# A change to a kernel

A Trainium2 kernel in Tile. Each change is traced through the code before it is run; then its result is given, and at the end why.

## The inputs

From the reference program:

~~~python
kernel_name = 'mk_conv_seq_d2_conv_nchw128_360a70'
~~~

The reference program's inputs, by name, type and shape:

~~~text
x: float32 [32, 128, 56, 56]
L0_conv_dw_kernel: float32 [128, 1, 7, 7]
L0_conv_dw_bias: float32 [128]
L0_conv_ln_gamma: float32 [128]
L0_conv_ln_beta: float32 [128]
L0_conv_Wg: float32 [128, 8]
L0_conv_bg: float32 [8]
L0_conv_W1: float32 [8, 128, 512]
L0_conv_b1: float32 [8, 512]
L0_conv_W2: float32 [8, 512, 128]
L0_conv_b2: float32 [8, 128]
L0_conv_layer_scale: float32 [128, 1, 1]
L1_conv_conv_w: float32 [64, 128, 3, 3]
L1_conv_bn1_g: float32 [64]
L1_conv_bn1_b: float32 [64]
L1_conv_bn1_m: float32 [64]
L1_conv_bn1_v: float32 [64]
L1_conv_cg1_w: float32 [4, 64, 1, 1]
L1_conv_cg1_b: float32 [4]
L1_conv_cgbn_g: float32 [4]
L1_conv_cgbn_b: float32 [4]
L1_conv_cgbn_m: float32 [4]
L1_conv_cgbn_v: float32 [4]
L1_conv_cg2_w: float32 [64, 4, 1, 1]
L1_conv_cg2_b: float32 [64]
L1_conv_tau: float32 [8, 1, 1]
~~~

## The kernel

This version passes the check below. Parts that the changes do not touch are left out, as marked.

~~~python
from contextlib import ExitStack
import concourse.bass as bass
import concourse.tile as tile
from concourse import mybir
from concourse._compat import with_exitstack
F32 = mybir.dt.float32
I32 = mybir.dt.int32
AF = mybir.ActivationFunctionType
ALU = mybir.AluOpType
AX = mybir.AxisListType
PSUM = bass.MemoryType.PSUM
DRAM = bass.MemoryType.DRAM
C = 128
H = W = 56
RP = 59
XL = 62 * RP + 6
NQ = H * RP
INT0 = 3 * RP + 3
NT = H // 2
E = 8
FF = 512
DD = 64
KF = 29
NPIX = H * W
P8 = 8
NB = H // P8
NP = NB * NB
NCB = NB + 1
PK = P8 * (P8 + 6)
CB = 8
BIG = 1.0e30
def interior(ap, h0, nh):
    at = INT0 + h0 * RP
    return ap[:, at : at + nh * RP].rearrange("p (h w) -> p h w", w=RP)[:, :, 0:W]
def rowbc(ap, n):
    return ap.rearrange("(o c) -> o c", o=1).broadcast_to([n, ap.shape[0]])
@with_exitstack
def conv_seq_kernel(ctx: ExitStack, tc: tile.TileContext, t: dict, out: bass.AP, dbg: dict):
    nc = tc.nc
    NI = t["xp"].shape[0]
    HI = NI // 2
    J = HI * NP
    cap = int(1.25 * (NI * NPIX) / E)
    NSLOT = E * cap
    assert NI % 4 == 0 and cap % 4 == 0
    const = ctx.enter_context(tc.tile_pool(name="const", bufs=1))
    route = ctx.enter_context(tc.tile_pool(name="route", bufs=1))
    route2 = ctx.enter_context(tc.tile_pool(name="route2", bufs=1))
    dram = ctx.enter_context(tc.tile_pool(name="dram", bufs=1, space=DRAM))
    banks = tc.tile_pool(name="psum", bufs=8, space=PSUM)
    psum = banks.__enter__()
    def bank(name):
        return psum.tile([128, 512], F32, tag="bank", name=name)
    def load(pool, name, shape, src, eng=None):
        s = pool.tile(shape, F32, name=name, tag=name)
        (eng or nc.sync).dma_start(out=s, in_=src)
        return s
    ident = load(const, "ident", [128, 128], t["ident"])
    ones = const.tile([128, 128], F32, name="ones")
    nc.vector.memset(ones, 1.0)
    eps6 = const.tile([128, 1], F32, name="eps6")
    nc.vector.memset(eps6, 1.0e-6)
    xf = dram.tile([J * 128, C], F32, name="xf")
    yf = dram.tile([NSLOT + 1, C], F32, name="yf")
    xfv = xf.rearrange("(j p) c -> p j c", p=128)
    gates = [route.tile([128, J], F32, name=f"gate{r}") for r in (1, 2)]
    rkey = tc.tile_pool(name="rkey", bufs=1)
    rk = rkey.__enter__()
    key = rk.tile([128, E, J], F32, name="key")
    firsts = [rk.tile([128, J], F32, name=f"first{r}") for r in (1, 2)]
    TG = 2 * NP
    with tc.tile_pool(name="a1", bufs=1) as a1, tc.tile_pool(name="a2", bufs=2) as a2, tc.tile_pool(
        name="a3", bufs=3
    ) as a3, tc.tile_pool(name="a4", bufs=4) as a4:
        dwbB = load(a1, "dwbB", [128, C], rowbc(t["dw_bias"], 128))
        gB = load(a1, "gB", [128, C], rowbc(t["ln_gamma"], 128))
        bB = load(a1, "bB", [128, C], rowbc(t["ln_beta"], 128))
        wg = load(a1, "wg", [C, 32], t["Wg"])
        bgB = load(a1, "bgB", [128, E], rowbc(t["bg"], 128))
        revi = load(a1, "revi", [128, E], rowbc(t["revi"], 128))
        def conv(g, c0, y):
            xt = a3.tile([PK, CB, 4 * NCB * NB], F32, name="xt")
            nc.sync.dma_start(out=xt, in_=t["x8"][g, c0 // CB])
            wt = a3.tile([PK, CB, 2, P8 * P8], F32, name="wt")
            nc.sync.dma_start(out=wt, in_=t["wt"][c0 // CB])
            xv = xt.rearrange("k c (h n q) -> k c h n q", h=2, n=2)
            for c4 in range(0, CB, 4):
                ps = bank("psa")
                for c in range(4):
                    for b in range(2):
                        for h in range(2):
                            nc.tensor.matmul(
                                ps[h * 64 : (h + 1) * 64, c * TG : (c + 1) * TG],
                                lhsT=wt[:, c4 + c, b, :],
                                rhs=xv[:, c4 + c, h, :, b * NB : b * NB + NP],
                                start=(b == 0),
                                stop=(b == 1),
                            )
                cs = slice(c0 + c4, c0 + c4 + 4)
                nc.vector.tensor_tensor(
                    out=y[:, :, cs],
                    in0=ps[:, : 4 * TG].rearrange("p (c t) -> p t c", c=4),
                    in1=dwbB[:, cs].unsqueeze(1).broadcast_to([128, TG, 4]),
                    op=ALU.add,
                )
        def block(g, y, lg, t0, n):
            yb = y[:, t0 : t0 + n, :]
            sd = a4.tile([128, n], F32, name="sd", tag="sd")
            nb = a4.tile([128, n], F32, name="nb", tag="nb")
            made = {}
            def stats():
                st = a2.tile([128, n, 6], F32, name="st", tag="st")
                for i in range(n):
                    nc.vector.bn_stats(out=st[:, i, :], in_=y[:, t0 + i, :])
                me, mo, qe, qo = (st[:, :, i] for i in (1, 4, 2, 5))
                df = a2.tile([128, n], F32, name="df", tag="df")
                nc.vector.tensor_tensor(out=df, in0=me, in1=mo, op=ALU.subtract)
                nc.vector.tensor_tensor(out=nb, in0=me, in1=mo, op=ALU.add)
                nc.vector.tensor_tensor(out=sd, in0=qe, in1=qo, op=ALU.add)
                nc.vector.scalar_tensor_tensor(
                    out=df, in0=df, scalar=C / 4.0, in1=df, op0=ALU.mult, op1=ALU.mult
                )
                nc.vector.tensor_tensor(out=sd, in0=sd, in1=df, op=ALU.add)
                nc.scalar.activation(sd, sd, AF.Sqrt, scale=1.0 / C, bias=eps6)
                nc.vector.reciprocal(sd, sd)
                nc.vector.scalar_tensor_tensor(
                    out=nb, in0=nb, scalar=-0.5, in1=sd, op0=ALU.mult, op1=ALU.mult
                )
            def norm():
                for i in range(n):
                    yi = y[:, t0 + i, :]
                    nc.scalar.activation(
                        yi, yi, AF.Identity, scale=sd[:, i : i + 1], bias=nb[:, i : i + 1]
                    )
                for w, op in ((gB, ALU.mult), (bB, ALU.add)):
                    nc.vector.tensor_tensor(
                        out=yb, in0=yb, in1=w.unsqueeze(1).broadcast_to([128, n, C]), op=op
                    )
                nc.scalar.dma_start(out=xfv[:, g * TG + t0 : g * TG + t0 + n, :], in_=yb)
            def across():
                made["yT"] = []
                for i0 in range(0, n, 4):
                    ni = min(4, n - i0)
                    pt = bank("pyt")
                    for i in range(ni):
                        nc.tensor.transpose(pt[:, i * 128 : (i + 1) * 128], y[:, t0 + i0 + i, :], ident)
                    yT = a4.tile([C, 512], F32, name="yT")
                    nc.scalar.copy(yT[:, : ni * 128], pt[:, : ni * 128])
                    made["yT"].append(yT)
            if n == 16:
                def logits():
                    pq = bank("plq")
                    for k in range(4):
                        nc.tensor.matmul(
                            pq[32 * k : 32 * (k + 1), :],
                            lhsT=wg,
                            rhs=made["yT"][k],
                            start=True,
                            stop=True,
                            tile_position=(0, 32 * k),
                        )
                    lq = made["lq"] = a2.tile([128, 512], F32, name="lq")
                    nc.scalar.copy(lq, pq)
                def back():
                    pl = bank("pl")
                    for i in range(4):
                        nc.tensor.transpose(
                            pl[:, i * 128 : (i + 1) * 128], made["lq"][:, i * 128 : (i + 1) * 128], ident
                        )
                    nc.vector.tensor_tensor(
                        out=lg[:, t0 : t0 + n, :].rearrange("p (k i) e -> p i k e", i=4),
                        in0=pl.rearrange("p (i k e) -> p i k e", i=4, k=4)[:, :, :, :E],
                        in1=bgB.unsqueeze(1).unsqueeze(1).broadcast_to([128, 4, 4, E]),
                        op=ALU.add,
                    )
            else:
                def logits():
                    pl = made["pl"] = bank("pl")
                    for i in range(n):
                        nc.tensor.matmul(
                            pl[:, i * E : (i + 1) * E],
                            lhsT=made["yT"][i // 4][:, i % 4 * 128 : (i % 4 + 1) * 128],
                            rhs=wg[:, :E],
                            start=True,
                            stop=True,
                        )
                def back():
                    nc.vector.tensor_tensor(
                        out=lg[:, t0 : t0 + n, :],
                        in0=made["pl"][:, : n * E].rearrange("p (t e) -> p t e", e=E),
                        in1=bgB.unsqueeze(1).broadcast_to([128, n, E]),
                        op=ALU.add,
                    )
            return [stats, norm, across, logits, back]
        def choose(g, lg):
            cut = slice(g * TG, (g + 1) * TG)
            bE = [128, TG, E]
            tops, hots = [], []
            cand = a1.tile(bE, F32, name="cand", tag="cand")
            for r in range(2):
                top = a2.tile([128, TG], F32, name=f"top{r}", tag=f"top{r}")
                first = firsts[r][:, cut]
                hot = a1.tile(bE, F32, name=f"hot{r}", tag=f"hot{r}")
                nc.vector.tensor_reduce(out=top, in_=lg, axis=AX.X, op=ALU.max)
                nc.vector.tensor_tensor(
                    out=cand, in0=lg, in1=top.unsqueeze(2).broadcast_to(bE), op=ALU.is_equal
                )
                nc.vector.tensor_tensor(
                    out=cand, in0=cand, in1=revi.unsqueeze(1).broadcast_to(bE), op=ALU.mult
                )
                nc.vector.tensor_reduce(out=first, in_=cand, axis=AX.X, op=ALU.max)
                nc.vector.tensor_tensor(
                    out=hot, in0=cand, in1=first.unsqueeze(2).broadcast_to(bE), op=ALU.is_equal
                )
                if r == 0:
                    nc.vector.scalar_tensor_tensor(
                        out=lg.rearrange("p t e -> p (t e)"),
                        in0=hot.rearrange("p t e -> p (t e)"),
                        scalar=-BIG,
                        in1=lg.rearrange("p t e -> p (t e)"),
                        op0=ALU.mult,
                        op1=ALU.add,
                    )
                tops.append(top)
                hots.append(hot)
            m1, e1 = tops
            w1, w2 = gates[0][:, cut], gates[1][:, cut]
            nc.vector.tensor_tensor(out=e1, in0=e1, in1=m1, op=ALU.subtract)
            nc.scalar.activation(e1, e1, AF.Exp)
            nc.vector.tensor_scalar(out=e1, in0=e1, scalar1=1.0, scalar2=None, op0=ALU.min)
            nc.vector.tensor_scalar(out=m1, in0=e1, scalar1=1.0, scalar2=None, op0=ALU.add)
            nc.vector.reciprocal(m1, m1)
            nc.vector.tensor_scalar(out=w1, in0=m1, scalar1=0.5, scalar2=1.0, op0=ALU.max, op1=ALU.min)
            nc.vector.tensor_tensor(out=w2, in0=e1, in1=w1, op=ALU.mult)
            hot = hots[0]
            nc.vector.tensor_tensor(out=hot, in0=hot, in1=hots[1], op=ALU.add)
            nc.vector.tensor_tensor(
                out=key[:, :, cut].rearrange("p e t -> p t e"),
                in0=hot,
                in1=w1.unsqueeze(2).broadcast_to(bE),
                op=ALU.mult,
            )
        NS = C // CB
        sizes = [16] * (TG // 16) + ([TG % 16] if TG % 16 else [])
        def plan(g, y):
            lg = a2.tile([128, TG, E], F32, name="lg")
            at = {}
            t0 = 0
            for b, n in enumerate(sizes):
                for i, phase in enumerate(block(g, y, lg, t0, n)):
                    at.setdefault(b * 3 // 2 + i, []).append(phase)
                t0 += n
            last = max(at)
            at[last + 1] = [lambda: choose(g, lg)]
            return at
        behind = {}
        for g in range(HI // 2):
            y = a2.tile([128, TG, C], F32, name="y")
            for k in range(NS):
                conv(g, k * CB, y)
# ... lines 261 to 270 left out
    psum_c = tc.tile_pool(name="psum_c", bufs=6, space=PSUM)
    psum = psum_c.__enter__()
    psum_r = tc.tile_pool(name="psum_r", bufs=2, space=PSUM)
    psumr = psum_r.__enter__()
    def rbank(name):
        return psumr.tile([128, 512], F32, tag="rbank", name=name)
    slot1 = route2.tile([128, J], I32, name="slot1")
    slot2 = route2.tile([128, J], I32, name="slot2")
    WV = 128 + J
    U = -(-WV // 128)
    NC = -(-cap // 128)
    I16 = mybir.dt.int16
    with tc.tile_pool(name="b1", bufs=1) as b1, tc.tile_pool(name="b2", bufs=2) as b2, tc.tile_pool(
        name="c1", bufs=1
    ) as c1, tc.tile_pool(name="c2", bufs=2) as c2, tc.tile_pool(name="c4", bufs=4) as c4:
# ... lines 286 to 292 left out
        W2 = c1.tile([C, E, FF // C, C], F32, name="W2")
        for e in range(E):
            nc.sync.dma_start(out=W2[:, e], in_=t["W2"][e].rearrange("(k p) c -> p k c", p=C))
        b1t = load(c1, "b1t", [C, E, FF // C], t["b1"].rearrange("(e k) p -> p e k", e=E))
        b2t = load(c1, "b2t", [128, E * C], rowbc(t["b2"].rearrange("e c -> (e c)"), 128))
        lsB = load(c1, "lsB", [C, C], rowbc(t["layer_scale"], C))
        nc.vector.tensor_tensor(
            out=W2.rearrange("p e k c -> p (e k) c"),
            in0=W2.rearrange("p e k c -> p (e k) c"),
            in1=lsB.unsqueeze(1).broadcast_to([C, E * FF // C, C]),
            op=ALU.mult,
        )
        b2v = b2t.rearrange("p (e c) -> p e c", e=E)
        nc.vector.tensor_tensor(out=b2v, in0=b2v, in1=lsB.unsqueeze(1).broadcast_to([128, E, C]), op=ALU.mult)
        zrow = c1.tile([1, C], F32, name="zrow")
        nc.vector.memset(zrow, 0.0)
        nc.sync.dma_start(out=yf[NSLOT : NSLOT + 1, :], in_=zrow)
        blocks = b1.tile([128, U, NC], F32, name="blocks")
        for u in range(U):
            nc.vector.tensor_scalar(
                out=blocks[:, u, :], in0=iota[:, :NC], scalar1=float(-u), scalar2=None, op0=ALU.add
            )
        token = b1.tile([128, WV], F32, name="token")
# ... lines 316 to 319 left out
        def count(op, thr, cnt, name):
            part = b2.tile([128, E], F32, name="part", tag="part")
            for e in range(E):
                junk = b2.tile([128, J], F32, name="junk", tag="junk")
# ... lines 324 to 332 left out
            pn = rbank(name)
            nc.tensor.matmul(pn[:, :E], lhsT=ones, rhs=part, start=True, stop=True)
            nc.vector.tensor_copy(cnt, pn[:, :E])
        thr = b1.tile([128, E], F32, name="thr")
        nc.vector.memset(thr, 0.5)
        for k in range(1, 25):
            step = 2.0 ** -k
            trial = b2.tile([128, E], F32, name="trial")
            cnt = b2.tile([128, E], F32, name="cnt")
            nc.vector.tensor_scalar(out=trial, in0=thr, scalar1=step, scalar2=None, op0=ALU.add)
            count(ALU.is_ge, trial, cnt, "pcnt")
            nc.vector.tensor_scalar(
                out=cnt, in0=cnt, scalar1=float(cap), scalar2=step, op0=ALU.is_ge, op1=ALU.mult
            )
            nc.vector.tensor_tensor(out=thr, in0=thr, in1=cnt, op=ALU.add)
        room = b1.tile([128, E], F32, name="room")
        count(ALU.is_gt, thr, room, "pgt")
        nc.vector.tensor_scalar(out=room, in0=room, scalar1=-1.0, scalar2=float(cap), op0=ALU.mult, op1=ALU.add)
        HJ = J // 2
        NQB = J // NB
        onesj = b1.tile([128, J], F32, name="onesj")
        nc.vector.memset(onesj, 1.0)
        s1f = b1.tile([128, J], F32, name="s1f")
        s2f = b1.tile([128, J], F32, name="s2f")
        nc.vector.memset(s1f, float(NSLOT))
        nc.vector.memset(s2f, float(NSLOT))
        def listing(e, ids):
            tie = b2.tile([128, J], F32, name="tie")
            keep = b2.tile([128, J], F32, name="keep")
            incl = b2.tile([128, J], F32, name="incl")
            rank = b2.tile([128, J], F32, name="rank")
            rows = b2.tile([128, NQB], F32, name="rows")
            base = b2.tile([128, NQB], F32, name="base")
            total = b2.tile([128, 1], F32, name="total")
            bank_ = {}
            steps = []
            def masks():
                nc.vector.tensor_scalar(
                    out=tie, in0=key[:, e, :], scalar1=thr[:, e : e + 1], scalar2=None, op0=ALU.is_equal
                )
                nc.vector.tensor_scalar(
                    out=keep, in0=key[:, e, :], scalar1=thr[:, e : e + 1], scalar2=None, op0=ALU.is_gt
                )
            steps.append(masks)
            def along(h):
                cut = slice(h * HJ, (h + 1) * HJ)
                bank_["t"], bank_["u"] = rbank("prt"), rbank("pru")
                nc.tensor.matmul(bank_["t"][:, :HJ], lhsT=m_row, rhs=tie[:, cut], start=True, stop=True)
                nc.tensor.matmul(bank_["u"][:, :HJ], lhsT=m_col, rhs=tie[:, cut], start=True, stop=True)
            def along2(h):
                cut = slice(h * HJ, (h + 1) * HJ)
                nc.vector.tensor_tensor_scan(
                    out=incl[:, cut],
                    data0=reset[:, cut],
                    data1=bank_["t"][:, :HJ],
                    initial=0.0,
# ... lines 389 to 391 left out
                nc.vector.tensor_tensor(
                    out=rank[:, cut], in0=bank_["u"][:, :HJ], in1=incl[:, cut], op=ALU.add
                )
            for h in range(2):
                steps.append(lambda h=h: along(h))
                steps.append(lambda h=h: along2(h))
            def sums():
                nc.vector.tensor_copy(rows, incl.rearrange("p (q c) -> p q c", c=NB)[:, :, NB - 1])
                nc.vector.tensor_reduce(out=total, in_=rows, axis=AX.X, op=ALU.add)
            def rowsums():
                pb = bank_["b"] = rbank("prb")
                nc.tensor.matmul(pb[:, :NQB], lhsT=m_block, rhs=rows, start=True, stop=True)
                nc.tensor.matmul(pb[:, 128 : 128 + NQB], lhsT=m_below, rhs=rows, start=True, stop=True)
                nc.tensor.matmul(pb[:, 256:257], lhsT=m_half, rhs=total, start=True, stop=True)
            def ranks():
                pb = bank_["b"]
                nc.vector.tensor_copy(total, pb[:, 256:257])
                nc.vector.tensor_tensor_scan(
                    out=base, data0=onesj[:, :NQB], data1=pb[:, :NQB], initial=total, op0=ALU.mult, op1=ALU.add
                )
                nc.vector.tensor_tensor(out=base, in0=pb[:, 128 : 128 + NQB], in1=base, op=ALU.add)
                rv = rank.rearrange("p (q c) -> p q c", c=NB)
                nc.vector.tensor_tensor(
                    out=rv, in0=rv, in1=base.unsqueeze(2).broadcast_to([128, NQB, NB]), op=ALU.add
                )
            def kept():
                nc.vector.scalar_tensor_tensor(
                    out=tie, in0=rank, scalar=room[:, e : e + 1], in1=tie, op0=ALU.is_lt, op1=ALU.mult
                )
                nc.vector.tensor_tensor(out=keep, in0=keep, in1=tie, op=ALU.add)
            def before():
                nc.vector.tensor_tensor_scan(
                    out=incl, data0=onesj, data1=keep, initial=0.0, op0=ALU.mult, op1=ALU.add
                )
            start = b2.tile([128, 4], F32, name="start")
            start_i = b2.tile([128, 1], I32, name="start_i")
            def starts():
                pb = bank_["s"] = rbank("pst")
                nc.tensor.matmul(pb[:, :1], lhsT=below, rhs=incl[:, J - 1 : J], start=True, stop=True)
            def starts2():
                pb = bank_["s"]
                nc.vector.tensor_scalar(
                    out=start[:, 0:1], in0=pb[:, :1], scalar1=float(e * cap - NSLOT), scalar2=None, op0=ALU.add
                )
                nc.vector.tensor_copy(start_i, pb[:, :1])
# ... lines 437 to 445 left out
            v = [b2.tile([128, WV], I16, name=f"v{i}") for i in range(2)]
            mv = b2.tile([128, WV], I16, name="mv")
            bit = b2.tile([128, WV], I16, name="bit")
            def shifts():
                nc.vector.memset(v[0][:, :128], 0.0)
                nc.vector.tensor_tensor(out=incl, in0=incl, in1=keep, op=ALU.subtract)
                nc.vector.tensor_tensor(out=rank, in0=iota[:, :J], in1=incl, op=ALU.subtract)
                nc.vector.scalar_tensor_tensor(
                    out=v[0][:, 128:], in0=rank, scalar=start[:, 2:3], in1=keep, op0=ALU.add, op1=ALU.mult
                )
            steps += [sums, rowsums, ranks, kept, before, starts, starts2, shifts]
            def move(k):
                a, b = v[k % 2], v[1 - k % 2]
                d = 1 << k
                nc.vector.tensor_single_scalar(bit, a, d, op=ALU.bitwise_and)
                nc.vector.tensor_scalar(out=bit, in0=bit, scalar1=0.0, scalar2=None, op0=ALU.is_gt)
                nc.vector.tensor_tensor(out=mv, in0=a, in1=bit, op=ALU.mult)
                nc.vector.tensor_tensor(out=b, in0=a, in1=mv, op=ALU.subtract)
                nc.vector.tensor_tensor(
                    out=b[:, : WV - d], in0=b[:, : WV - d], in1=mv[:, d:], op=ALU.add
                )
# ... lines 467 to 469 left out
            val = b2.tile([128, U * 128], F32, name="val")
            hot = b2.tile([128, U, NC], F32, name="hot")
            def values():
                a = v[nbit % 2]
                vl = val[:, :WV]
                nc.vector.scalar_tensor_tensor(
                    out=vl, in0=a, scalar=128.0, in1=token, op0=ALU.mult, op1=ALU.add
                )
                nc.vector.scalar_tensor_tensor(out=vl, in0=a, scalar=0.0, in1=vl, op0=ALU.is_gt, op1=ALU.mult)
                if WV < U * 128:
                    nc.vector.memset(val[:, WV:], 0.0)
                nc.vector.tensor_scalar(
                    out=hot, in0=blocks, scalar1=start[:, 3:4], scalar2=None, op0=ALU.is_equal
                )
            def collect():
                pi = bank_["i"] = rbank("pid")
                for u in range(U):
                    nc.tensor.matmul(
                        pi[:, :NC],
                        lhsT=val[:, u * 128 : (u + 1) * 128],
                        rhs=hot[:, u, :],
                        start=(u == 0),
                        stop=(u == U - 1),
                    )
            def done():
                nc.vector.tensor_copy(ids, bank_["i"][:, :NC])
            steps += [values, collect, done]
            def slots(r, s):
                if r == 0:
                    nc.vector.scalar_tensor_tensor(
                        out=incl, in0=incl, scalar=start[:, 0:1], in1=keep, op0=ALU.add, op1=ALU.mult
                    )
                nc.vector.scalar_tensor_tensor(
                    out=tie, in0=firsts[r], scalar=float(E - e), in1=incl, op0=ALU.is_equal, op1=ALU.mult
                )
                nc.vector.tensor_tensor(out=s, in0=s, in1=tie, op=ALU.add)
            late = [lambda: slots(0, s1f), lambda: slots(1, s2f)]
            return steps, late
        def fetch(e, ids, c0):
            ns = min(512, cap - c0 * 128)
            xg = c4.tile([128, 4, C], F32, name="xg")
            xT = c2.tile([C, 512], F32, name="xT")
            pt = bank("pxt")
            for q in range(-(-ns // 128)):
                n = min(128, ns - q * 128)
                nc.gpsimd.indirect_dma_start(
                    out=xg[:n, q, :],
                    out_offset=None,
                    in_=xf,
                    in_offset=bass.IndirectOffsetOnAxis(ap=ids[:n, c0 + q : c0 + q + 1], axis=0),
                )
                nc.tensor.transpose(pt[:, q * 128 : q * 128 + n], xg[:n, q, :], ident[:n, :n])
            nc.vector.tensor_copy(xT[:, :ns], pt[:, :ns])
            return ns, xT
        def spans(ns):
            full = ns // 128
            return ([(128, slice(0, full))] if full else []) + (
                [(ns % 128, slice(full, full + 1))] if ns % 128 else []
            )
        def expert(e, c0, ns, xT):
            hT = c2.tile([C, FF // C, 512], F32, name="hT")
            for f in range(FF // C):
                ph = bank("ph")
                nc.tensor.matmul(
                    ph[:, :ns], lhsT=W1[:, e, f * C : (f + 1) * C], rhs=xT[:, :ns], start=True, stop=True
                )
                nc.scalar.activation(hT[:, f, :ns], ph[:, :ns], AF.Gelu, bias=b1t[:, e, f : f + 1])
            py = bank("py")
            for q in range(-(-ns // 128)):
                n = min(128, ns - q * 128)
                for f in range(FF // C):
                    nc.tensor.matmul(
                        py[:n, q * C : (q + 1) * C],
                        lhsT=hT[:, f, q * 128 : q * 128 + n],
                        rhs=W2[:, e, f, :],
                        start=(f == 0),
                        stop=(f == FF // C - 1),
                    )
            yo = c4.tile([128, 4, C], F32, name="yo")
            row0 = e * cap + c0 * 128
            for n, q in spans(ns):
                nq = q.stop - q.start
                nc.vector.tensor_tensor(
                    out=yo[:n, q],
                    in0=py[:n, q.start * C : q.stop * C].rearrange("p (q c) -> p q c", c=C),
                    in1=b2v[:n, e : e + 1, :].broadcast_to([n, nq, C]),
                    op=ALU.add,
                )
                at = row0 + q.start * 128
                nc.sync.dma_start(
                    out=yf[at : at + nq * n, :].rearrange("(q p) c -> p q c", p=n), in_=yo[:n, q]
                )
        def idtile():
            return b2.tile([128, NC], I32, name="ids")
        ids = idtile()
        steps, late = listing(0, ids)
        for s in steps:
            s()
        chunks = list(range(0, NC, 4))
        now = fetch(0, ids, 0)
        for e in range(E):
            todo = late
            if e + 1 < E:
                ids2 = idtile()
                steps, late = listing(e + 1, ids2)
                todo = todo + steps
            per = -(-len(todo) // (len(chunks) - 1))
            for i, c0 in enumerate(chunks):
                if i + 1 < len(chunks):
                    then = fetch(e, ids, chunks[i + 1])
                elif e + 1 < E:
                    then = fetch(e + 1, ids2, 0)
                expert(e, c0, *now)
                now = then
                for s in todo[:per]:
                    s()
                todo = todo[per:]
            if e + 1 < E:
                ids = ids2
        nc.vector.tensor_copy(slot1, s1f)
        nc.vector.tensor_copy(slot2, s2f)
    psum_r.__exit__(None, None, None)
    psum_c.__exit__(None, None, None)
    rkey.__exit__(None, None, None)
    d1 = ctx.enter_context(tc.tile_pool(name="d1", bufs=1))
    d2 = ctx.enter_context(tc.tile_pool(name="d2", bufs=2))
    d4 = ctx.enter_context(tc.tile_pool(name="d4", bufs=4))
    psum = ctx.enter_context(tc.tile_pool(name="psum_d", bufs=7, space=PSUM))
    psum1 = ctx.enter_context(tc.tile_pool(name="psum_g", bufs=1, space=PSUM))
    eps5 = d1.tile([128, 1], F32, name="eps5")
    nc.vector.memset(eps5, 1.0e-5)
    def batchnorm(name, n):
        p = load(d1, name, [n, 5], t[name])
        scale = d1.tile([n, 1], F32, name=name + "_scale")
        shift = d1.tile([n, 1], F32, name=name + "_shift")
        nc.scalar.activation(scale, p[:, 0:1], AF.Sqrt, bias=eps5[:n])
        nc.vector.reciprocal(scale, scale)
        nc.vector.tensor_tensor(out=scale, in0=scale, in1=p[:, 1:2], op=ALU.mult)
        nc.vector.tensor_tensor(out=shift, in0=p[:, 4:5], in1=p[:, 3:4], op=ALU.subtract)
        nc.vector.tensor_tensor(out=shift, in0=shift, in1=scale, op=ALU.mult)
        nc.vector.tensor_tensor(out=shift, in0=shift, in1=p[:, 2:3], op=ALU.add)
        return scale, shift
    cw = load(d1, "cw", [C, 9, DD], t["conv_w"])
    bsc, bsh = batchnorm("bn1", 128)
    g1 = load(d1, "g1", [128, 8], t["cg1"])
    g2 = load(d1, "g2", [8, 128], t["cg2"])
    g2b = load(d1, "g2b", [128, 1], t["cg2_b"])
    gsc, gbi = batchnorm("cgbn", 8)
    tau = load(d1, "tau", [128, 1], t["tau"])
    neg = load(d1, "neg", [128, 128], t["neg"])
    meanw = load(d1, "meanw", [128, 128], t["meanw"])
    rw = load(d1, "rw", [2 * W, 4 * KF], t["rw"])
    rh = load(d1, "rh", [2 * H, 4 * KF], t["rh"])
    ih = load(d1, "ih", [4 * KF, 2 * H], t["ih"])
    iw = load(d1, "iw", [4 * KF, 2 * W], t["iw"])
    def layer1_input(pr):
        xps = []
        for i in range(2):
            xp = d4.tile([C, XL], F32, name="xp")
            nc.sync.dma_start(out=xp, in_=t["xp"][pr + i * HI])
            xps.append(xp)
        def step(rb):
            j0 = pr * NP + rb * NB
            xs = d2.tile([128, NB, C], F32, name="xs")
            nc.sync.dma_start(out=xs, in_=xfv[:, j0 : j0 + NB, :])
            for s, gate in zip((slot1, slot2), gates):
                y = d4.tile([128, NB, C], F32, name="y")
                for m in range(NB):
                    nc.gpsimd.indirect_dma_start(
                        out=y[:, m, :],
                        out_offset=None,
                        in_=yf,
                        in_offset=bass.IndirectOffsetOnAxis(ap=s[:, j0 + m : j0 + m + 1], axis=0),
                    )
                nc.vector.tensor_tensor(
                    out=y,
                    in0=y,
                    in1=gate[:, j0 : j0 + NB].unsqueeze(2).broadcast_to([128, NB, C]),
                    op=ALU.mult,
                )
                nc.vector.tensor_tensor(out=xs, in0=xs, in1=y, op=ALU.add)
            for m0 in range(0, NB, 4):
                nm = min(4, NB - m0)
                pt = bank("pxs")
                for m in range(nm):
                    nc.tensor.transpose(pt[:, m * 128 : (m + 1) * 128], xs[:, m0 + m, :], ident)
                pv = pt[:, : nm * 128].rearrange("p (m i r s) -> p i r m s", m=nm, i=2, r=P8)
                for i in range(2):
                    px = interior(xps[i], rb * P8, P8)[:, :, m0 * P8 : (m0 + nm) * P8]
                    px = px.rearrange("p r (m s) -> p r m s", m=nm)
                    nc.vector.tensor_tensor(out=px, in0=px, in1=pv[:, i], op=ALU.add)
        return xps, [lambda rb=rb: step(rb) for rb in range(NB)]
    following = layer1_input(0)
    def ahead():
        if following[1]:
            following[1].pop(0)()
    while following[1]:
        ahead()
    def across(src, n, to, copy):
        for i0 in range(0, n, 4):
            ni = min(4, n - i0)
            pt = bank("pt")
            for i in range(ni):
                s = src(i0 + i)
                m = to.shape[0]
                nc.tensor.transpose(pt[:m, i * 128 : (i + 1) * 128], s, ident)
            copy(
                to[:, i0 : i0 + ni, :].rearrange("p i c -> p (i c)"),
                pt[: to.shape[0], : ni * 128],
            )
            yield i0
    def along(frm, i0, n, by, to, copy):
        ni = min(4, n - i0)
        M = by.shape[1]
        pm = bank("pm")
        for i in range(ni):
            nc.tensor.matmul(
                pm[:, i * M : (i + 1) * M], lhsT=frm[:, i0 + i, :], rhs=by, start=True, stop=True
            )
        copy(to(i0, ni), pm[:, : ni * M])
    def transform(src, n, mid, by, to, copy1, copy2):
        last = None
        for i0 in across(src, n, mid, copy1):
            if last is not None:
                along(mid, last, n, by, to, copy2)
            last = i0
        along(mid, last, n, by, to, copy2)
    dve, act = nc.vector.tensor_copy, nc.scalar.copy
    K2 = 2 * KF
    for pr in range(NI // 2):
        xps = following[0]
        following = layer1_input(pr + 1) if pr + 1 < NI // 2 else ([], [])
        feat = d1.tile([128, NPIX], F32, name="feat")
        F0 = d2.tile([2 * W, NT, 128], F32, name="F0", tag="mid")
        T1 = d1.tile([128, H * K2], F32, name="T1", tag="chan")
        pg = psum1.tile([128, 128], F32, name="pg")
        rows = across(lambda j: feat[:, j * 2 * W : (j + 1) * 2 * W], NT, F0, dve)
        def behind(j0):
            along(F0, j0, NT, rw, lambda j, n: T1[:, 2 * j * K2 : 2 * (j + n) * K2], act)
            for j in range(j0, j0 + 4):
                nc.tensor.matmul(
                    pg, lhsT=F0[:, j, :], rhs=F0[:, j, :], start=(j == 0), stop=(j == NT - 1)
                )
        for g in range(NT // 4 + 2):
            if g < NT // 4:
                h0 = 8 * g
                pf = bank("pf")
                for k in range(9):
                    o = ((k // 3) * 3 + h0) * RP + (k % 3) * 3
                    for i in range(2):
                        nc.tensor.matmul(
                            pf[i * DD : (i + 1) * DD, : 8 * W],
                            lhsT=cw[:, k, :],
# ... lines 723 to 735 left out
        T2 = d2.tile([2 * H, KF, 128], F32, name="T2", tag="mid")
        Q = d1.tile([128, K2, K2], F32, name="Q")
# ... lines 738 to 748 left out
        nrm = d2.tile([128, 1], F32, name="nrm")
        gb = d2.tile([128, 128], F32, name="gb")
        nc.vector.scalar_tensor_tensor(
            out=gb, in0=pg, scalar=1.0, in1=ident, op0=ALU.mult, op1=ALU.mult, accum_out=nrm
        )
        nc.scalar.activation(nrm, nrm, AF.Sqrt, scale=float(NPIX), bias=eps6)
        nc.vector.reciprocal(nrm, nrm)
        nc.vector.tensor_scalar(
            out=gb, in0=pg, scalar1=nrm, scalar2=float(NPIX), op0=ALU.mult, op1=ALU.mult
        )
        pgt = bank("pgt")
        nc.tensor.transpose(pgt[:, :128], gb, ident)
        at_ = d2.tile([128, 128], F32, name="at_")
        nc.vector.tensor_scalar(out=at_, in0=pgt[:, :128], scalar1=nrm, scalar2=tau, op0=ALU.mult, op1=ALU.mult)
        nc.vector.tensor_tensor(out=at_, in0=at_, in1=neg, op=ALU.add)
        mx = d2.tile([128, 1], F32, name="mx")
        nc.vector.tensor_reduce(out=mx, in_=at_, axis=AX.X, op=ALU.max, negate=True)
        zs = d2.tile([128, 1], F32, name="zs")
        nc.scalar.activation(at_, at_, AF.Exp, bias=mx, accum_out=zs)
        nc.vector.reciprocal(zs, zs)
        nc.vector.tensor_scalar(out=at_, in0=at_, scalar1=zs, scalar2=None, op0=ALU.mult)
        pat = bank("pat")
        nc.tensor.transpose(pat[:, :128], at_, ident)
        attn = d2.tile([128, 128], F32, name="attn")
        nc.vector.tensor_copy(attn, pat[:, :128])
        def attend(g):
            pre = bank("pre")
            pim = bank("pim")
            ftf = feat[:, 8 * g * W : 8 * (g + 1) * W]
            nc.tensor.matmul(pre[:, : 8 * W], lhsT=attn, rhs=ftf, start=True, stop=True)
            nc.tensor.matmul(pim[:, : 8 * W], lhsT=meanw, rhs=ftf, start=True, stop=True)
            sr = d2.tile([128, 8 * W], F32, name="sr")
            si = d2.tile([128, 8 * W], F32, name="si")
# ... lines 782 to 784 left out
            for i in range(2):
                oa = d2.tile([DD, 8, W], F32, name="oa")
# ... lines 787 to 789 left out
                nc.vector.tensor_tensor(out=oa, in0=oa, in1=interior(xps[i], 8 * g, 8)[:DD], op=ALU.add)
                nc.sync.dma_start(out=out[pr + i * HI, :DD, 8 * g : 8 * g + 8, :], in_=oa)
        cc, cs = Q[:, :KF, :KF], Q[:, :KF, KF:]
        scq, ssq = Q[:, KF:, :KF], Q[:, KF:, KF:]
        X = d1.tile([128, 2, KF, KF], F32, name="X")
        Y = d1.tile([128, 2, KF, KF], F32, name="Y")
# ... lines 796 to 801 left out
        NF = 2 * KF * KF
        rest = list(range(NT // 4))
        for f0 in range(0, NF, 421):
            f1 = min(NF, f0 + 421)
            attend(rest.pop(0))
            pq = bank("pq")
            nc.tensor.matmul(pq[:8, : f1 - f0], lhsT=g1, rhs=Xf[:, f0:f1], start=True, stop=True)
            c1_ = d2.tile([8, 421], F32, name="c1_")
            nc.scalar.activation(c1_[:, : f1 - f0], pq[:8, : f1 - f0], AF.Gelu, scale=gsc, bias=gbi)
            pq2 = bank("pq2")
            nc.tensor.matmul(pq2[:, : f1 - f0], lhsT=g2, rhs=c1_[:, : f1 - f0], start=True, stop=True)
            gt = d2.tile([128, 421], F32, name="gt")
            nc.scalar.activation(gt[:, : f1 - f0], pq2[:, : f1 - f0], AF.Sigmoid, bias=g2b)
# ... lines 815 to 825 left out
        T3 = d2.tile([4 * KF, KF, 128], F32, name="T3", tag="mid")
        T4 = d1.tile([128, K2 * H], F32, name="T4", tag="chan")
# ... lines 828 to 832 left out
        T5 = d2.tile([4 * KF, NT, 128], F32, name="T5", tag="mid")
        def absolute(j0, pm):
            for i in range(2):
                ob = d2.tile([128, 2, 4, W], F32, name="ob")
                nc.scalar.activation(
                    ob[DD:],
                    pm[i * DD : (i + 1) * DD].rearrange("p (j b w) -> p b j w", b=2, w=W),
                    AF.Abs,
                )
                px = xps[i][DD:, INT0 : INT0 + H * RP].rearrange("p (b j w) -> p b j w", b=2, w=RP)
                nc.vector.tensor_tensor(out=ob[DD:], in0=ob[DD:], in1=px[:, :, j0 : j0 + 4, :W], op=ALU.add)
                po = out[pr + i * HI, DD:].rearrange("c (b j) w -> c b j w", b=2)
                nc.sync.dma_start(out=po[:, :, j0 : j0 + 4, :], in_=ob[DD:])
        def finish(j0):
            pm = bank("pm")
            for j in range(4):
                nc.tensor.matmul(
                    pm[:, j * 2 * W : (j + 1) * 2 * W], lhsT=T5[:, j0 + j, :], rhs=iw, start=True, stop=True
                )
            absolute(j0, pm[:, : 8 * W])
        last = None
        for j0 in across(lambda j: T4[:, bass.DynSlice(j, 4 * KF, step=NT)], NT, T5, dve):
            if last is not None:
                finish(last)
                if j0 == 16:
                    ahead()
            last = j0
        finish(last)
        while following[1]:
            ahead()
def constants(np):
# ... lines 864 to 869 left out
    R = np.concatenate([cos, sin], 1)
    alpha = np.tile(np.where((k == 0) | (k == KF - 1), 1.0, 2.0), 2)
# ... lines 872 to 894 left out
    return {
        "ident": np.eye(128, dtype=f),
        "below": (p[:, None] < p[None, :]).astype(f),
        "order": order,
# ... lines 899 to 902 left out
        "eye2": np.tile(np.eye(DD), (2, 1)).astype(f),
# ... lines 904 to 908 left out
def layouts(np, v):
# ... lines 910 to 917 left out
    big[:, :, 3 : 3 + H, 3 : 3 + W] = x
    x8 = np.zeros((n // 4, C // CB, P8, P8 + 6, CB, 2, 2, NCB, NB), f)
    for w in range(P8 + 6):
        cols = big[:, :, :, w : w + W : P8].reshape(2, n // 4, 2, C // CB, CB, NCB, P8, NB)
        x8[:, :, :, w] = cols.transpose(1, 3, 6, 4, 0, 2, 5, 7)
    taps = L0["dw_kernel"].reshape(C // CB, CB, 7, 7)
# ... lines 924 to 938 left out
    def bn(v, g, b, m, bias):
        return np.tile(np.stack([v, g, b, m, bias], 1), (2, 1))
    return {
        "xp": xp,
        "x8": x8.reshape(n // 4, C // CB, PK, CB, 4 * NCB * NB),
        "wt": wt.reshape(C // CB, PK, CB, 2, P8 * P8),
        "iota": np.arange(128 + n // 2 * NP, dtype=f),
        "reset": np.tile((np.arange(NB) > 0).astype(f), n // 2 * NB),
# ... lines 947 to 961 left out
        "cg2_b": np.tile(L1["cg2_b"], 2)[:, None],
        "tau": np.tile(np.repeat(L1["tau"].reshape(8), 8), 2)[:, None],
    }
def kernel(**inputs):
# ... lines 966 to 972 left out
    for name, a in {**layouts(_np, inputs), **constants(_np)}.items():
        a = _np.ascontiguousarray(a)
        arrays[f"in_{name}_dram"] = a
        t[name] = nc.dram_tensor(
# ... lines 977 to 979 left out
    out = nc.dram_tensor("out_0_dram", shape, F32, kind="ExternalOutput").ap()
    with _tile.TileContext(nc) as tc:
        conv_seq_kernel(tc, t, out, {})
    r = _run(nc, [arrays], core_ids=[0])
    return r.results[0]["out_0_dram"]
~~~

## The check

Each version is built for the chip and then run in the instruction-level simulator with its race detector on. The run must end, and the outputs must be finite and agree with the reference within bounds. A version can fail by a data race, a semaphore race, a deadlock, NaN or inf, wrong values, a read of memory that it has not written, or a refusal by the build. The simulator fills memory that was never written with NaN and refuses most reads of bytes that still belong to an earlier tile. Tile gives a tile its slot at its first write; tiles of one tag take their slots in the order in which the code first writes them, while other ready work may be reordered; a deadlock over slots is found when the kernel is built.

## Change 1, to the kernel above

~~~diff
--- before.py
+++ after.py
@@ -28,6 +28,7 @@
 NCB = NB + 1
 PK = P8 * (P8 + 6)
 CB = 8
+PITCH = 144
 BIG = 1.0e30
 def interior(ap, h0, nh):
     at = INT0 + h0 * RP
@@ -60,10 +61,9 @@
     nc.vector.memset(ones, 1.0)
     eps6 = const.tile([128, 1], F32, name="eps6")
     nc.vector.memset(eps6, 1.0e-6)
-    xf = dram.tile([J * 128, C], F32, name="xf")
+    xf = dram.tile([J * 128, PITCH], F32, name="xf")
     yf = dram.tile([NSLOT + 1, C], F32, name="yf")
     xfv = xf.rearrange("(j p) c -> p j c", p=128)
-    gates = [route.tile([128, J], F32, name=f"gate{r}") for r in (1, 2)]
     rkey = tc.tile_pool(name="rkey", bufs=1)
     rk = rkey.__enter__()
     key = rk.tile([128, E, J], F32, name="key")
@@ -136,7 +136,7 @@
                     nc.vector.tensor_tensor(
                         out=yb, in0=yb, in1=w.unsqueeze(1).broadcast_to([128, n, C]), op=op
                     )
-                nc.scalar.dma_start(out=xfv[:, g * TG + t0 : g * TG + t0 + n, :], in_=yb)
+                nc.scalar.dma_start(out=xfv[:, g * TG + t0 : g * TG + t0 + n, :C], in_=yb)
             def across():
                 made["yT"] = []
                 for i0 in range(0, n, 4):
@@ -224,20 +224,25 @@
                 tops.append(top)
                 hots.append(hot)
             m1, e1 = tops
-            w1, w2 = gates[0][:, cut], gates[1][:, cut]
+            meta = a1.tile([128, TG, PITCH - C], F32, name="meta", tag="meta")
+            nc.gpsimd.memset(meta, 0.0)
+            w1, w2 = meta[:, :, 0], meta[:, :, 1]
             nc.vector.tensor_tensor(out=e1, in0=e1, in1=m1, op=ALU.subtract)
             nc.scalar.activation(e1, e1, AF.Exp)
             nc.vector.tensor_scalar(out=e1, in0=e1, scalar1=1.0, scalar2=None, op0=ALU.min)
             nc.vector.tensor_scalar(out=m1, in0=e1, scalar1=1.0, scalar2=None, op0=ALU.add)
             nc.vector.reciprocal(m1, m1)
-            nc.vector.tensor_scalar(out=w1, in0=m1, scalar1=0.5, scalar2=1.0, op0=ALU.max, op1=ALU.min)
-            nc.vector.tensor_tensor(out=w2, in0=e1, in1=w1, op=ALU.mult)
+            nc.vector.tensor_scalar(out=m1, in0=m1, scalar1=0.5, scalar2=1.0, op0=ALU.max, op1=ALU.min)
+            nc.vector.tensor_copy(w1, m1)
+            nc.vector.tensor_tensor(out=w2, in0=e1, in1=m1, op=ALU.mult)
+            nc.vector.tensor_copy(meta[:, :, 2], firsts[0][:, cut])
+            nc.scalar.dma_start(out=xfv[:, cut, C:], in_=meta)
             hot = hots[0]
             nc.vector.tensor_tensor(out=hot, in0=hot, in1=hots[1], op=ALU.add)
             nc.vector.tensor_tensor(
                 out=key[:, :, cut].rearrange("p e t -> p t e"),
                 in0=hot,
-                in1=w1.unsqueeze(2).broadcast_to(bE),
+                in1=m1.unsqueeze(2).broadcast_to(bE),
                 op=ALU.mult,
             )
         NS = C // CB
@@ -507,8 +512,9 @@
             return steps, late
         def fetch(e, ids, c0):
             ns = min(512, cap - c0 * 128)
-            xg = c4.tile([128, 4, C], F32, name="xg")
+            xg = c4.tile([128, 4, PITCH], F32, name="xg")
             xT = c2.tile([C, 512], F32, name="xT")
+            gates = []
             pt = bank("pxt")
             for q in range(-(-ns // 128)):
                 n = min(128, ns - q * 128)
@@ -518,15 +524,28 @@
                     in_=xf,
                     in_offset=bass.IndirectOffsetOnAxis(ap=ids[:n, c0 + q : c0 + q + 1], axis=0),
                 )
-                nc.tensor.transpose(pt[:, q * 128 : q * 128 + n], xg[:n, q, :], ident[:n, :n])
+                nc.tensor.transpose(pt[:, q * 128 : q * 128 + n], xg[:n, q, :C], ident[:n, :n])
+            gate = c4.tile([128, 4], F32, name="gate")
+            gat2 = c4.tile([128, 4], F32, name="gat2")
+            for n, q in spans(ns):
+                for to, i, op in ((gate, 0, ALU.is_equal), (gat2, 1, ALU.not_equal)):
+                    nc.vector.scalar_tensor_tensor(
+                        out=to[:n, q],
+                        in0=xg[:n, q, C + 2],
+                        scalar=float(E - e),
+                        in1=xg[:n, q, C + i],
+                        op0=op,
+                        op1=ALU.mult,
+                    )
+                nc.vector.tensor_tensor(out=gate[:n, q], in0=gate[:n, q], in1=gat2[:n, q], op=ALU.add)
             nc.vector.tensor_copy(xT[:, :ns], pt[:, :ns])
-            return ns, xT
+            return ns, xT, gate
         def spans(ns):
             full = ns // 128
             return ([(128, slice(0, full))] if full else []) + (
                 [(ns % 128, slice(full, full + 1))] if ns % 128 else []
             )
-        def expert(e, c0, ns, xT):
+        def expert(e, c0, ns, xT, gate):
             hT = c2.tile([C, FF // C, 512], F32, name="hT")
             for f in range(FF // C):
                 ph = bank("ph")
@@ -554,6 +573,12 @@
                     in0=py[:n, q.start * C : q.stop * C].rearrange("p (q c) -> p q c", c=C),
                     in1=b2v[:n, e : e + 1, :].broadcast_to([n, nq, C]),
                     op=ALU.add,
+                )
+                nc.vector.tensor_tensor(
+                    out=yo[:n, q],
+                    in0=yo[:n, q],
+                    in1=gate[:n, q].unsqueeze(2).broadcast_to([n, nq, C]),
+                    op=ALU.mult,
                 )
                 at = row0 + q.start * 128
                 nc.sync.dma_start(
@@ -631,8 +656,8 @@
         def step(rb):
             j0 = pr * NP + rb * NB
             xs = d2.tile([128, NB, C], F32, name="xs")
-            nc.sync.dma_start(out=xs, in_=xfv[:, j0 : j0 + NB, :])
-            for s, gate in zip((slot1, slot2), gates):
+            nc.sync.dma_start(out=xs, in_=xfv[:, j0 : j0 + NB, :C])
+            for s in (slot1, slot2):
                 y = d4.tile([128, NB, C], F32, name="y")
                 for m in range(NB):
                     nc.gpsimd.indirect_dma_start(
@@ -641,12 +666,6 @@
                         in_=yf,
                         in_offset=bass.IndirectOffsetOnAxis(ap=s[:, j0 + m : j0 + m + 1], axis=0),
                     )
-                nc.vector.tensor_tensor(
-                    out=y,
-                    in0=y,
-                    in1=gate[:, j0 : j0 + NB].unsqueeze(2).broadcast_to([128, NB, C]),
-                    op=ALU.mult,
-                )
                 nc.vector.tensor_tensor(out=xs, in0=xs, in1=y, op=ALU.add)
             for m0 in range(0, NB, 4):
                 nm = min(4, NB - m0)
~~~

### Trace

1. Hunks in order.
 - `PITCH = 144`, and `xf` grows to `[J * 128, PITCH]` in DRAM. The `route` pair `gates` is removed.
 - The `norm` store now targets columns `:C`.
 - `choose` gains the tile `meta` (pool a1, one slot, 98x16 F32), a GpSimd memset, writes to its columns 0, 1 and 2, and a ScalarE-queue DMA to columns `C:`. `m1` now holds the first gate.
 - `fetch` widens `xg` to 4x144, adds `gate` and `gat2` (c4, four slots), and returns three values.
 - `expert` takes `gate` and multiplies `yo` by it.
 - `step` reads `xfv[..., :C]` and loses its gate multiply.

2. `xf` rows: is every byte written before the gather reads it? `norm` writes `g * TG + t0 : g * TG + t0 + n, :C`, and `choose` writes `xfv[:, cut, C:]`. TG is 2*49 = 98, and the sizes are six blocks of 16 plus one of 2. For g=0 the blocks cover j 0..15, 16..31, ..., 96..97, and meta covers j 0..97. The last g, HI//2 - 1, ends at HI/2*98 = J. Columns 0..127 and 128..143 together fill the row. Columns 131..143 carry zeros, because `nc.gpsimd.memset(meta, 0.0)` covers all 16 columns before the three column writes. No hole remains.

3. Shapes of the meta DMA: the source is [128,98,16], and the target is [128,98,16] with j stride 128*144 and p stride 144. Each run is 64 bytes. The descriptor count is 128*98/16 = 784 per engine, plus one. The Trainium skill's DMA page puts the HWDGE limit at 65,535 per engine, so this is far below.

4. Are the memset, the column writes and the DMA ordered? All of them touch the same tile `meta`, so Tile sees write-after-write between GpSimd and VectorE and read-after-write to the DMA. At g=1 the one-slot tag is first written by the GpSimd memset, which must wait for g=0's DMA. That DMA waits for g=0's memset and for VectorE work of g=0 (`tensor_copy(w1, m1)`, `w2`, and the copy of `firsts[0]`). The Exp on ScalarE precedes the DMA on that queue and feeds `w1` and `w2`, and that DMA does not wait for g=1's `meta`. There is no cycle.

5. Values in `choose`. Previously w1 = clamp(reciprocal(1+e1)) and w2 = e1*w1. Now `m1` is clamped in place, `w1` is its copy, and `w2 = e1 * m1`. `key` uses `m1`, the same number as before. `e1` is intact when w2 is made. Column 2 is `firsts[0][:, cut]`, written by the reduce in pass r=0. Pass r=1 writes `firsts[1]`, so the copy reads the first choice. The strided fp32 outputs have a 64-byte step in SBUF, which is a legal VectorE write.

6. Space in phase A, assuming no left-out tile.
 - a1: 512*3+128+32+32+3*3136+6272 = 17408.
 - a2: 2*(50176+384+64+2048+3136+392+392) = 113184.
 - a3: 3*(7168+4096) = 33792.
 - a4: 4*(64+64+2048) = 8704.
 - const: about 1028.
 - rkey: 40J.
 - route2: 8J if placed at that point.

 This sums to 174116 + 48J. `m_below` results at `pb[:, 128 : 128 + NQB]` need NQB <= 128, so J <= 896. At J=784 the total is 211748 against about 208 KiB, so an exact comparison is needed. The growth is 6272 for meta minus 8J for the removed gates. At J=784 that is 6272-6272 = 0, the same size as the passing kernel. At J=882 it shrinks. At J=686 the total is 207044, almost 6 KiB below the limit, and smaller J falls further. The sum closes for every J.

7. Space in the expert phase: `xg` gains 4*256 = 1024 bytes, and `gate` and `gat2` gain 128 bytes before padding. The removed gates give back 8J. At J=784 this is a net drop of about 5 KB. At J=98 the net growth is a few hundred bytes, while all J-sized tiles are small. Phase D loses the gates and gains nothing.

8. The gather: `out=xg[:n, q, :]` is [n,144] and `in_=xf` is the full 144-wide tensor, so the row pitch and the moved width agree. The transpose reads `xg[:n, q, :C]`, giving 128 output partitions by n. That matches `pt[:, q * 128 : q * 128 + n]`.

9. Gate tiles in `fetch`. cap = 490*NI. For NI=4, cap is 1960 and NC is 16. Chunk 0 has ns=512 and spans [(128, 0:4)]. A middle chunk, c0=4, has the same. For c0=12, ns = 1960-1536 = 424 and spans are [(128, 0:3), (40, 3:4)]. The reads `xg[:n, q, C + 2]` and `xg[:n, q, C + i]` are [n,nq], and the gather wrote exactly those partitions (128 for q 0..2, 40 for q 3). Nothing unwritten is read. `spans` is defined below `fetch` but before the first call `now = fetch(0, ids, 0)`, so the name resolves.

10. Is the gate choice right? `slots` tests `firsts[r]` against `float(E - e)`, so the first-choice code for expert e is E-e. The gate is (first == E-e)*w1 + (first != E-e)*w2. A token listed under e as first choice gets w1+0, and as second choice 0+w2. The two choices differ because `-BIG` is added at the first hot entry. The codes are small exact integers, and a gathered copy keeps its bits. The look-ahead call `fetch(e + 1, ids2, 0)` passes its own e, so the code compared is E-(e+1), as needed.

11. Padding slots: can an unfilled id bring NaN? Its row of `xf` is fully written per step 2, so the gate is finite. The ids themselves are made by unchanged lines, partly left out in `listing`. No slot of a kept token points there, and dropped choices go to row NSLOT, filled from `zrow`. Zero needs no gate.

12. Operand rules: the two `scalar_tensor_tensor` reads are SBUF tensors starting at partition 0, the same quadrant, so the VectorE hang rule in the Trainium skill is not met. The scalar is an immediate. `ALU.not_equal` is a new enum name. No printed line defines it and the Trainium skill does not say, so a small uncertainty stays; it is a plain comparison beside `is_equal`.

13. `expert`: `*now` carries three values for `ns, xT, gate`. The old expression was gate*(py+b2), applied after the gather. The new one is (py+b2)*gate before the store, once per slot row, over both spans. `gate[:n, q].unsqueeze(2)` is [n,nq,1], broadcast to [n,nq,C]. The multiply follows the add on `yo` and precedes the DMA, and Tile tracks all three on one tile.

14. Slots of `gate`, `gat2` and `xg`: four each. `fetch` runs one chunk ahead, so in code order at most two `gate` tiles are live. The VectorE gate ops wait for the gathers, and so does the following `xT` copy through the transposes. No new circular wait appears.

15. `step`: `xs` is [128,7,128] from `:C`, equal in shape. Both `y` tiles are added ungated, because the `yf` rows are already scaled. The removed block used only `gate`, and no other printed line reads the old `gates`. Lines 261 to 270 are left out and are not judged.

16. Weighing: no race, hole or wrong index was found. The riskiest new access is the read of `xg[:n, q, C + 2]` and its neighbours. It is closed by `nc.scalar.dma_start(out=xfv[:, cut, C:], in_=meta)` together with the full-row gather. The remaining doubt is the enum name and tracking of the split-column DRAM writes. The forecast is that the version passes.

Verdict before the run: it passes the check (chance of passing: 88 in 100).

### Result

The version passed the check. It also gave the right result on a Trainium2 chip.

## Why change 1 passed

A near version produced NaN or inf:

~~~text
NonfiniteError: xf_75 has 1536 nan elements, 8.333333333333332% of the runs that the gather moves
~~~

From that version to this one:

~~~diff
--- before.py
+++ after.py
@@ -29,5 +29,4 @@
 PK = P8 * (P8 + 6)
 CB = 8
-ROW = C + 4
 PITCH = 144
 BIG = 1.0e30
@@ -226,5 +225,6 @@
                 hots.append(hot)
             m1, e1 = tops
-            meta = a2.tile([128, TG, 4], F32, name="meta")
+            meta = a1.tile([128, TG, PITCH - C], F32, name="meta", tag="meta")
+            nc.gpsimd.memset(meta, 0.0)
             w1, w2 = meta[:, :, 0], meta[:, :, 1]
             nc.vector.tensor_tensor(out=e1, in0=e1, in1=m1, op=ALU.subtract)
@@ -237,6 +237,5 @@
             nc.vector.tensor_tensor(out=w2, in0=e1, in1=m1, op=ALU.mult)
             nc.vector.tensor_copy(meta[:, :, 2], firsts[0][:, cut])
-            nc.vector.memset(meta[:, :, 3], 0.0)
-            nc.scalar.dma_start(out=xfv[:, cut, C:ROW], in_=meta)
+            nc.scalar.dma_start(out=xfv[:, cut, C:], in_=meta)
             hot = hots[0]
             nc.vector.tensor_tensor(out=hot, in0=hot, in1=hots[1], op=ALU.add)
~~~

The fragile access is the gather in `fetch`: `out=xg[:n, q, :]` from `in_=xf` moves whole rows of `PITCH` = 144 columns, though only columns 0 to 130 are ever used. Every one of the 144 must therefore have been written. `norm` fills `:C`, columns 0 to 127. `nc.scalar.dma_start(out=xfv[:, cut, C:], in_=meta)` fills columns 128 to 143. `nc.gpsimd.memset(meta, 0.0)` covers the 13 columns of `meta` that the three column writes leave alone.

The near version stored a 4-wide `meta` to `xfv[:, cut, C:ROW]`, with `ROW = C + 4`, so columns 132 to 143 were never written. Those 12 of 144 columns are 8.333% of a row, and 128 rows of 12 make the 1536 NaN elements that the message names in `xf_75`. The checker tests the bytes the gather moves, used or not.

The deciding rule, that never-written memory is NaN, comes from the stated check, and the message applies it to the gathered runs. No printed line reads columns 132 to 143 of `xg`, so harm on a chip from the near version is unlikely. That was not run.

The trace in hindsight. The forecast was right. Step 2 decided it, by adding columns 0..127 and 128..143 to the full row and naming the memset; step 8 matched the gather's 144-wide move to that row. No step that decides the result is false. Recounted and agreeing: 784 descriptors per engine, 174116 + 48J, 211748 at J=784, cap 1960 with a last chunk of 424. The pass settles step 12's doubt about `ALU.not_equal` and step 16's about the split-column DRAM writes, for this run. Step 6 rested on assuming no left-out tile, and step 11 partly on unprinted lines of `listing`. Step 6's last sentence is too wide: at J=882 its own sum, with `route2` counted, is 216452, above about 208 KiB.

To carry over. When a DRAM row is widened and gathered whole, add up the column ranges that each store writes and compare them with the full width that the gather moves, including padding that no later instruction reads.
